# Sequence features to third order, masked attention, and routed plus shared experts

A Trainium2 kernel in raw Bass, and a series of changes to it. Each change is traced through the code, then its result is given.

Each engine runs its own program over 32 tiles of 128 tokens, and semaphores alone order the engines. In iteration i, PE computes attention for tile i, adds up and transposes tile i+1, projects the features of tile i+2 in ten steps through B[1] and B[2], and builds the features of tile i+3 in B[0] and B[3]. `d` does layer norms, softmax and the weighting of the projections, `a` copies PSUM banks out and evaluates `Exp`, and `pool` forms third-order products, adds channels and takes roots. In `project` and `three`, operands are split into a high part and a remainder, and each product is the sum of three matmuls. After the loop the tokens pass a shared expert, and are scattered by expert and passed through the routed experts.

## The inputs

The reference program's inputs, by name, type and shape:

~~~text
x: float32 [64, 64, 7]
L0_tok_W: float32 [128, 4680]
L0_tok_b: float32 [128]
L0_attn_w_qkv: float32 [1536, 128]
L0_attn_u_qkv: float32 [128]
L0_attn_sigma_qkv: float32 []
L0_attn_w_out: float32 [128, 512]
L0_attn_b_out: float32 [128]
L0_attn_u_out: float32 [512]
L0_attn_sigma_out: float32 []
L0_attn_temperature: float32 []
L0_ffn_gate_w: float32 [8, 128]
L0_ffn_w1: float32 [8, 512, 128]
L0_ffn_w2: float32 [8, 128, 512]
L0_ffn_w3: float32 [8, 512, 128]
L0_ffn_sw1: float32 [512, 128]
L0_ffn_sw2: float32 [128, 512]
~~~

## The kernel

This version passes the check below. Parts that the changes do not touch are left out, as marked.

~~~python
from contextlib import ExitStack
import concourse.bass as bass
from concourse import mybir
F32 = mybir.dt.float32
F32R = mybir.dt.float32r
BF16 = mybir.dt.bfloat16
I32 = mybir.dt.int32
U32 = mybir.dt.uint32
ALU = mybir.AluOpType
ACT = mybir.ActivationFunctionType
AX = mybir.AxisListType.X
P = 128
SEQS, LEN, CHANNELS = 64, 64, 8
TILES = SEQS * LEN // P
DIM = 128
HEADS, HEAD_DIM = 8, 64
PAIRS = HEADS // 2
INNER = HEADS * HEAD_DIM
EXPERTS, HIDDEN = 8, 512
HC = HIDDEN // P
SORTED = TILES + EXPERTS - 1
ROW = DIM + 1
C2 = CHANNELS * CHANNELS
C3 = C2 * CHANNELS
LOW = 1 + CHANNELS + C2
UC = C3 // P
EPS = 1e-5
NO_TOKEN = 1 << 20
GROUP = 4
GROUPS = TILES // GROUP
FILL = SORTED // 3
SMALL_STEPS, NORM_STEPS, ROUTE_STEPS = 15, 11, 21
SQUARED_STEP = 7
def spread(ap, axis, shape):
    return ap.unsqueeze(axis).to_broadcast(shape)
def build(nc, x_next, x_prev, w_low, w_high, tok_b, wqkv_t, wqkv, u_qkv, wout_t, wout, u_out, b_out,
          scalars, gate_t, w13_t, w2_t, sw1_t, sw2_t, square, mask_c, steps, out):
    with ExitStack() as ctx:
        def sb(name, shape, dt=F32):
            return ctx.enter_context(nc.sbuf_tensor(name, shape, dt))
        def sem(name):
            return ctx.enter_context(nc.semaphore(name))
        x2T_dram = nc.dram_tensor("x2_columns", [P, TILES * P], F32, kind="Internal").ap()
        sorted_rows = nc.dram_tensor("sorted_rows", [SORTED * P, ROW], F32, kind="Internal").ap()
# ... lines 45 to 52 left out
        def parts(flat, *sizes):
            at = 0
            for size in sizes:
                yield flat[:, at:at + size]
                at += size
# ... lines 58 to 177 left out
        B = [ctx.enter_context(nc.psum_tensor(f"bank{n}", [P, 512], F32)) for n in range(8)]
# ... lines 179 to 251 left out
            def spill(t):
                sp.wait_ge(x2T_sb, t + 1)
                sp.dma_start(x2T_dram[:, bass.ds(t * P, P)], x2t[:]).then_inc(x2T_sent, 16)
            def load_group(g):
                sp.dma_start(xg_in[:, g % 2, :], x2T_dram[:, g * GROUP * P:(g + 1) * GROUP * P]) \
                    .then_inc(xg_loaded[g % 2], 16)
# ... lines 258 to 287 left out
        def _(pool):
# ... lines 289 to 294 left out
            G = nc.gpsimd
            def level3(s, first=False):
                if not first:
                    pool.wait_ge(u4_psum, s)
                shape = [P, 1, C2, CHANNELS]
                def by3(t):
                    return t[:].rearrange("p (o a c) -> p o a c", o=1, c=CHANNELS)
                G.tensor_tensor(by3(e3), spread(low[:, bass.ds(s, 1), 1 + CHANNELS:LOW], 3, shape),
                                spread(v[:, bass.ds(s, 1), :], 2, shape), ALU.mult)
                G.tensor_tensor(by3(g4), spread(g3[:, bass.ds(s, 1), :], 3, shape),
                                spread(vh[:, bass.ds(s, 1), :], 2, shape), ALU.mult).then_inc(e3_ready, 1)
            def add_channels(s):
                pool.wait_ge(z_sb, 2 * s + 2)
                G.tensor_tensor(z4[:], z[:, 0:4, :], z[:, 4:8, :], ALU.add).then_inc(tree, 1)
                pool.wait_ge(tree, 3 * s + 1)
                G.tensor_tensor(z4[:, 0:2, :], z4[:, 0:2, :], z4[:, 2:4, :], ALU.add).then_inc(tree, 1)
                pool.wait_ge(tree, 3 * s + 2)
                G.tensor_tensor(z1[:], z4[:, 0, :], z4[:, 1, :], ALU.add).then_inc(tree, 1)
            def root(n, done, t):
                pool.wait_ge(done, 3 * t + 3)
                G.tensor_tensor(rstd[:, n, 1:2], rstd[:, n, 0:1], powers[:, 0:1], ALU.pow) \
                    .then_inc(rooted[n], 1)
            def iteration(i, f, u, acc):
                if acc:
                    root(0, ln1, i + 1)
                if f:
                    level3(i + 3)
                root(1, ln2, i)
                if u:
                    add_channels(i + 2)
            pool.wait_ge(small, SMALL_STEPS)
            level3(0, True)
            pool.wait_ge(norm_step, SQUARED_STEP)
            G.tensor_tensor(fac[:, 2:4], fac[:, 2:4], powers[:, 1:2].to_broadcast([P, 2]), ALU.pow) \
                .then_inc(norm_root, 1)
            level3(1)
            add_channels(0)
            root(0, ln1, 0)
            level3(2)
            add_channels(1)
            with pool.Fori(0, TILES - 3) as i:
                iteration(i, True, True, True)
            iteration(TILES - 3, False, True, True)
            iteration(TILES - 2, False, False, True)
            iteration(TILES - 1, False, False, False)
            nc.gpsimd.iota(x2[:, :, DIM:ROW].bitcast(I32), pattern=[[P, TILES], [1, 1]], base=0,
                           channel_multiplier=1).then_inc(ids_written, 1)
            pool.wait_ge(pos_ready, 1)
            pool.wait_ge(x2_kept, TILES)
            pool.wait_ge(ids_written, 1)
            for t in range(TILES):
                nc.gpsimd.indirect_dma_start(
                    out=sorted_rows[:, :], out_offset=bass.IndirectOffsetOnAxis(ap=pos[:, t:t + 1], axis=0),
                    in_=x2[:, t, :], in_offset=None).then_inc(scattered, 16)
            for g in range(GROUPS):
                pool.wait_ge(out_sent[g], 16)
            for j in range(SORTED):
# ... lines 352 to 359 left out
        def _(a):
            A = nc.scalar
# ... lines 362 to 367 left out
            for n in range(2):
                A.copy(vow[:, 0, n * 512:(n + 1) * 512], B[5 - 5 * n][:]).then_inc(ww_hi, 1)
            a.wait_ge(ld_sn, 80)
            A.activation(fac[:, 0:1], scal[:, 2:3], ACT.Exp).then_inc(exp_temp, 1)
            def low_features(s, first=False):
                if not first:
                    a.wait_ge(u4_psum, s)
                A.copy(low_tile[:], low[:, bass.ds(s, 1), :].rearrange("p o a -> p (o a)")).then_inc(low_ready, 1)
            def features_hi(s):
                a.wait_ge(u4_psum, s + 1)
                A.copy(uth[:].rearrange("p c t -> p (c t)"), B[0][:]).then_inc(u4_hi, 1)
                A.copy(lowth[:], B[3][0:LOW, 0:P]).then_inc(u4_hi, 1)
            def x_hi(t):
                a.wait_ge(xT_psum, t + 1)
                A.copy(xTh[:], B[3][:, 2 * P:3 * P]).then_inc(xT_hi, 1)
                A.copy(xT[:], B[3][:, 2 * P:3 * P]).then_inc(xT_hi, 1)
            def x2_transposed(t, first=False):
                a.wait_ge(x2T_psum, t + 1)
                if not first:
                    a.wait_ge(x2T_sent, 16 * t)
                A.copy(x2t[:], B[4][:, 0:P]).then_inc(x2T_sb, 1)
            def keep_x2(t):
                a.wait_ge(x2_ready, t + 1)
                A.copy(x2[:, bass.ds(t, 1), 0:DIM].rearrange("p o d -> p (o d)"), x2n[:]).then_inc(x2_kept, 1)
            def iteration(i, f, acc, prev=True, second=False):
                for n in range(2):
                    a.wait_ge(g_psum, 2 * i + (n + 1))
                    A.activation(xqk[:, 2 * n:2 * n + 2].rearrange("p c s h q -> p (c s h q)"), B[5 + n][:],
                                 ACT.Copy, scale=fac[:, 1:2]).then_inc(g_sb, 1)
                for n in range(2):
                    a.wait_ge(vo_psum, 2 * i + (n + 1))
                    A.copy(xvo[:, 4 * n:4 * n + 4, :].rearrange("p h d -> p (h d)"), B[7 - 2 * n][:]) \
                        .then_inc(vo_sb, 1)
                if f:
                    low_features(i + 3)
                if prev:
                    keep_x2(i - 1)
                a.wait_ge(shifted, i + 1)
                A.activation(prob[:], prob[:], ACT.Exp).then_inc(exp_done, 1)
                if acc:
                    x_hi(i + 1)
                a.wait_ge(p_psum, i + 1)
                A.copy(pz[0:LEN, :, :, 0, :],
                       B[6][0:LEN, :].rearrange("k (c h q) -> k c h q", c=PAIRS, h=2)).then_inc(pA_sb, 1)
                if prev:
                    x2_transposed(i - 1, second)
                if f:
                    features_hi(i + 3)
# ... lines 416 to 436 left out
            def x_group_hi(g, k, first=False):
                if not first:
                    a.wait_ge(up_psum, (g - 1) * HC)
                a.wait_ge(xg_loaded[k], (g - k) * 8 + 16)
                A.copy(xgh[:, k, :], xg_in[:, k, :]).then_inc(xg_hi, 1)
            def gelus(g, k, first=False):
                if not first:
                    a.wait_ge(down_psum, g - 1)
                for c in range(HC):
                    a.wait_ge(up_psum, g * HC + (c + 1))
                    A.activation(gelu[k][c], B[c][:], ACT.Gelu).then_inc(gelu_done, 1)
# ... lines 448 to 459 left out
            def silu(j, k):
                a.wait_ge(eu_psum, j + 1)
                nc.scalar.activation(act[:, k, :], B[1 + 2 * k][:], ACT.Silu).then_inc(silu_done, 1)
            def rows_transposed(j, k):
                a.wait_ge(rT_psum, j + 1)
                nc.scalar.copy(rowsT[:, k, :], B[0][:, 0:P]).then_inc(rT_sb, 1)
            def result(j, k, reused=True):
                a.wait_ge(ed_psum, j + 1)
                if reused:
                    a.wait_ge(y_sent[k], (j - k) * 8)
                nc.scalar.copy(y[:, k, :], B[6][:, 0:DIM]).then_inc(y_done, 1)
# ... lines 471 to 487 left out
        def _(d):
            V = nc.vector
            d.wait_ge(ld_x, 32)
            n_small = 0
            def step(ins):
                nonlocal n_small
                ins.then_inc(small, 1)
                n_small += 1
                d.wait_ge(small, n_small)
            lev = [P, TILES, CHANNELS, CHANNELS]
            def outer(out_, left, right):
                return V.tensor_tensor(out_.rearrange("p t (a c) -> p t a c", c=CHANNELS), spread(left, 3, lev),
                                       spread(right, 2, lev), ALU.mult)
# ... lines 501 to 524 left out
            def remainder(out_, x_, hi, done):
                return V.tensor_tensor(out_, x_, hi.bitcast(F32), ALU.subtract).then_inc(done, 1)
            for c in range(UC):
                d.wait_ge(w_hi, c + 1)
# ... lines 529 to 532 left out
            for n in range(2):
                V.tensor_copy(qkw[:, 4 * n:4 * n + 4, :].rearrange("p h d -> p (h d)"), B[3 + n][:]) \
                    .then_inc(qkw_sb, 1)
            for n in range(2):
                d.wait_ge(ww_hi, n + 1)
                cols = slice(n * 512, (n + 1) * 512)
                remainder(vow[:, 1, cols], B[5 - 5 * n][:], vow[:, 0, cols], ww_lo)
            nq = 3 * INNER // P
            n_norm = 0
            def nstep(ins):
                nonlocal n_norm
                ins.then_inc(norm_step, 1)
                n_norm += 1
                d.wait_ge(norm_step, n_norm)
# ... lines 547 to 549 left out
            nstep(V.tensor_copy(wtwu[:], B[7][:, 0:1 + PAIRS]))
            V.tensor_tensor(sqs[:, 0:nq], wu[:, 0:nq], wu[:, 0:nq], ALU.mult)
            V.tensor_tensor(sqs[:, nq:nq + 1], wu[:, nq:nq + 1], wu[:, nq:nq + 1], ALU.mult)
            nstep(V.tensor_tensor(sqs[:, 16:17 + PAIRS], wtwu[:], wtwu[:], ALU.mult))
            V.reduce_sum(nrm[:, 0:1], sqs[:, 0:nq], axis=AX)
            V.tensor_copy(nrm[:, 1:2], sqs[:, 16:17])
# ... lines 556 to 559 left out
            nstep(V.reciprocal(fac[:, 6:8], sqs[:, 1:4:2]))
            nstep(V.tensor_tensor(fac[:, 2:4], sqs[:, 0:4:2], fac[:, 6:8], ALU.mult))
            d.wait_ge(norm_root, 1)
            nstep(V.tensor_tensor(fac[:, 4:6], fac[:, 2:4], scal[:, 0:2], ALU.mult))
            d.wait_ge(exp_temp, 1)
            nstep(V.tensor_tensor(fac[:, 1:2], fac[:, 4:5], fac[:, 4:5], ALU.mult))
            nstep(V.tensor_tensor(fac[:, 1:2], fac[:, 1:2], fac[:, 0:1], ALU.mult))
            nstep(V.tensor_tensor(fac[:, 6:7], fac[:, 4:5], fac[:, 5:6], ALU.mult))
            assert n_norm == NORM_STEPS
            def one(ap):
                return ap.rearrange("p o c -> p (o c)")
            def carry():
                V.tensor_copy(scrap[:], ones[:, 0:1])
            def layer_norm(n, done, t, src, dst):
                V.bn_stats(stats[:, n, :], src).then_inc(done, 1)
                d.wait_ge(done, 3 * t + 1)
                carry()
                V.bn_aggr(meanvar[:, n, :], stats[:, n, :]).then_inc(done, 1)
                d.wait_ge(done, 3 * t + 2)
                V.tensor_scalar(rstd[:, n, 0:1], meanvar[:, n, 1:2], EPS, None, ALU.add).then_inc(done, 1)
                def finish():
                    d.wait_ge(rooted[n], t + 1)
                    return V.tensor_scalar(dst, src, meanvar[:, n, 0:1], rstd[:, n, 1:2], ALU.subtract, ALU.mult)
                return finish
            def weigh(s, half, first=False):
                cs = slice(half * 4, half * 4 + 4)
                d.wait_ge(y_psum, 2 * s + (half + 1))
                if half == 0 and not first:
                    d.wait_ge(tree, 3 * s - 2)
                V.tensor_tensor(z[:, cs, :], B[1 + half][:].rearrange("p (c d) -> p c d", c=4),
                                spread(v[:, bass.ds(s, 1), cs].rearrange("p o c -> p (o c)"), 2, [P, 4, DIM]),
                                ALU.mult).then_inc(z_sb, 1)
            def tile_h(t):
                return one(h[:, bass.ds(t, 1), :])
            def first_norm(t):
                d.wait_ge(h_psum, t + 1)
                V.tensor_tensor(tile_h(t), B[3][:, P:P + DIM], tokb[:], ALU.add).then_inc(h_read, 1)
                d.wait_ge(h_read, t + 1)
                carry()
                layer_norm(0, ln1, t, tile_h(t), xn[:])().then_inc(xn_ready, 1)
                V.tensor_tensor(tile_h(t), tile_h(t), bout[:], ALU.add).then_inc(h_biased, 1)
            def x_lo(t):
                d.wait_ge(xT_hi, 2 * t + 2)
                remainder(xTl[:], B[3][:, 2 * P:3 * P], xTh[:], xT_lo)
            def features_lo(s):
                d.wait_ge(u4_hi, 2 * s + 2)
                remainder(utl[:].rearrange("p c t -> p (c t)"), B[0][:], uth[:].rearrange("p c t -> p (c t)"),
                          u4_lo)
                remainder(lowtl[:], B[3][0:LOW, 0:P], lowth[:], u4_lo)
            def residual(t):
                d.wait_ge(att_psum, t + 1)
                d.wait_ge(h_biased, t + 1)
                V.scalar_tensor_tensor(tile_h(t), B[7][:, 0:DIM], fac[:, 6:7], tile_h(t), ALU.mult, ALU.add) \
                    .then_inc(h2_done, 1)
            def second_norm(t, first=False):
                if not first:
                    d.wait_ge(x2_kept, t)
                    d.wait_ge(x2T_psum, t)
                d.wait_ge(h2_done, t + 1)
                carry()
                finish = layer_norm(1, ln2, t, tile_h(t), x2n[:])
                return lambda: finish().then_inc(x2_ready, 1)
            def keep_logits(t):
                d.wait_ge(lg_psum, t + 1)
                V.tensor_copy(one(logits[:, bass.ds(t, 1), :]), B[4][:, P:P + EXPERTS]).then_inc(lg_sb, 1)
            def iteration(i, f, u, acc, prev=True):
                if acc:
                    first_norm(i + 1)
                d.wait_ge(s_psum, i + 1)
                sc = B[4][:].rearrange("p (c k) -> p c k", k=LEN)
                V.tensor_reduce(rowmax[:], sc, AX, ALU.max).then_inc(soft, 1)
                d.wait_ge(soft, i + 1)
                V.tensor_tensor(prob[:], sc, spread(rowmax[:], 2, [P, HEADS, LEN]), ALU.subtract) \
                    .then_inc(shifted, 1)
                if u:
                    weigh(i + 2, 0)
                d.wait_ge(exp_done, i + 1)
                V.reduce_sum(rinv[:, 0, :], prob[:], axis=AX).then_inc(summed, 1)
                d.wait_ge(summed, 2 * i + 1)
                V.reciprocal(rinv[:, 1, :], rinv[:, 0, :]).then_inc(summed, 1)
                d.wait_ge(summed, 2 * i + 2)
                V.tensor_tensor(prob[:], prob[:], spread(rinv[:, 1, :], 2, [P, HEADS, LEN]), ALU.mult) \
                    .then_inc(normalised, 1)
                if acc:
                    x_lo(i + 1)
                d.wait_ge(p_psum, i + 1)
                V.tensor_copy(pz[LEN:P, :, :, 1, :],
                              B[6][LEN:P, :].rearrange("k (c h q) -> k c h q", c=PAIRS, h=2)).then_inc(pB_sb, 1)
                if prev:
                    keep_logits(i - 1)
                residual(i)
                finish = second_norm(i, not prev)
                if u:
                    weigh(i + 2, 1)
                finish()
                if f:
                    features_lo(i + 3)
            features_lo(0)
            weigh(0, 0, True)
            weigh(0, 1)
            first_norm(0)
            x_lo(0)
            features_lo(1)
            weigh(1, 0)
            weigh(1, 1)
            features_lo(2)
            d.wait_ge(sw_hi, 1)
            remainder(sw1[:, 1, :], sw1_in, sw1[:, 0, :], sw_lo)
            iteration(0, True, True, True, False)
            with d.Fori(1, TILES - 3) as i:
                iteration(i, True, True, True)
            iteration(TILES - 3, False, True, True)
            iteration(TILES - 2, False, False, True)
            iteration(TILES - 1, False, False, False)
            keep_logits(TILES - 1)
            def x_group_lo(g, k):
                d.wait_ge(xg_hi, g + 1)
                remainder(xgl[k], xg_in[:, k, :], xgh[:, k, :], xg_lo)
# ... lines 678 to 680 left out
            def rstep(ins):
                nonlocal n_route
                ins.then_inc(route, 1)
                n_route += 1
                d.wait_ge(route, n_route)
            te = [P, TILES, EXPERTS]
            d.wait_ge(lg_sb, TILES)
            V.memset(zeros[:], 0.0)
            rstep(V.tensor_reduce(best[:, 0, :], logits[:], AX, ALU.max))
            rstep(V.tensor_tensor(pick[:], logits[:], spread(best[:, 0, :], 2, te), ALU.is_equal))
            rstep(V.tensor_tensor(pick[:], pick[:], spread(rev_expert, 1, te), ALU.mult))
            rstep(V.tensor_reduce(best[:, 1, :], pick[:], AX, ALU.max))
            rstep(V.tensor_tensor(oh[:], spread(rev_expert, 1, te), spread(best[:, 1, :], 2, te), ALU.is_equal))
# ... lines 694 to 696 left out
            rstep(V.tensor_tensor_scan(incl[:].rearrange("p e t -> p (e t)"),
                                       tot[:].rearrange("p e t -> p (e t)"), zeros[:], 0.0, ALU.add, ALU.add))
            last = incl[:, :, TILES - 1]
            start, count, ntiles, end_t, base = (rt[:, n, :] for n in range(5))
            V.memset(start[:, 0:1], 0.0)
            rstep(V.tensor_copy(start[:, 1:EXPERTS], last[:, 0:EXPERTS - 1]))
            rstep(V.tensor_tensor(count, last, start, ALU.subtract))
            rstep(V.tensor_tensor(over[:], spread(count, 2, [P, EXPERTS, TILES]),
                                  spread(tile_edges, 1, [P, EXPERTS, TILES]), ALU.is_gt))
            rstep(V.reduce_sum(ntiles, over[:], axis=AX))
            rstep(V.tensor_tensor_scan(end_t, ntiles, zeros[:, 0:EXPERTS], 0.0, ALU.add, ALU.add))
            rstep(V.tensor_tensor(base, end_t, ntiles, ALU.subtract))
            rstep(V.scalar_tensor_tensor(base, base, float(P), start, ALU.mult, ALU.subtract))
            rstep(V.tensor_tensor(off[:], incl[:], tot[:], ALU.subtract))
            rstep(V.tensor_tensor(off[:], off[:], spread(base, 2, [P, EXPERTS, TILES]), ALU.add))
            rstep(V.tensor_tensor(pick[:], off[:].rearrange("p e t -> p t e"),
                                  B[6][:, 0:TILES * EXPERTS].rearrange("p (t e) -> p t e", e=EXPERTS), ALU.add))
            rstep(V.tensor_tensor(pick[:], pick[:], oh[:], ALU.mult))
            rstep(V.reduce_sum(pos_f[:], pick[:], axis=AX))
            V.tensor_copy(pos[:], pos_f[:]).then_inc(pos_ready, 1)
# ... lines 717 to 721 left out
            def add_shared(g, k):
                d.wait_ge(down_psum, g + 1)
                hg = h[:, bass.ds(g * GROUP, GROUP), :].rearrange("p t d -> p (t d)")
                V.tensor_tensor(hg, hg, B[4 + k][:], ALU.add).then_inc(added, 1)
# ... lines 726 to 735 left out
            def keep_ids(j, k):
                d.wait_ge(rows_in[k], (j - k) * 8 + 16)
                V.tensor_copy(ids[:, bass.ds(j, 1)], rows[:, k, DIM:ROW].bitcast(U32)).then_inc(id_kept, 1)
            def gate(j, k):
                d.wait_ge(silu_done, j + 1)
                V.tensor_tensor(hid[:, k, :], act[:, k, :], B[2 + 2 * k][:], ALU.mult).then_inc(hid_done, 1)
            def hidden_transposed(j, k):
                d.wait_ge(hT_psum, j + 1)
                V.tensor_copy(hidT[:, k, :, :].rearrange("p c t -> p (c t)"), B[5][:]).then_inc(hT_sb, 1)
# ... lines 745 to 759 left out
        def _(pe):
            T = nc.tensor
            def mm(out_, lhsT, rhs, start=True, stop=True):
                return T.matmul(out_, lhsT, rhs, start=start, stop=stop)
            def col(c, n=P):
                return slice(c * n, (c + 1) * n)
            def place(hd):
                return hd % 2 * PAIRS + hd // 2
            pe.wait_ge(ld_c, 64)
            pe.wait_ge(small, 1)
            mm(B[1][:, 0:TILES * CHANNELS], before, v[:].rearrange("p t c -> p (t c)")).then_inc(s1_psum, 1)
            pe.wait_ge(small, 3)
            per = 512 // C2
            for n in range(TILES // per):
                last = mm(B[2 + n][:], before, e2[:, n * per:(n + 1) * per, :].rearrange("p t c -> p (t c)"))
            last.then_inc(s2_psum, 1)
            pe.wait_ge(ld_sn, 80)
            pe.wait_ge(ld_att, 64)
            pe.wait_ge(small, SMALL_STEPS)
            for n in range(2):
                rows_ = slice(n * HEAD_DIM, (n + 1) * HEAD_DIM)
                for c in range(PAIRS):
                    last = mm(B[3 + n][:, col(c)], wqkv_sb[rows_, c, :], wqkv_sb[rows_, PAIRS + c, :])
                last.then_inc(ww_psum, 1)
            for n in range(2):
                rows_ = slice(n * HEAD_DIM, (n + 1) * HEAD_DIM)
                for c in range(PAIRS):
                    last = mm(B[5 - 5 * n][:, col(c)], wqkv_sb[rows_, 2 * PAIRS + c, :], woutT[rows_, c, :])
                last.then_inc(ww_psum, 1)
            nq = 3 * INNER // P
            for c in range(nq):
                mm(B[6][:, c:c + 1], wqkvT_in[:, col(c)], uq[:])
            for c in range(PAIRS):
                last = mm(B[6][:, nq:nq + 1], woutT[:, c, :], uo[:, c:c + 1], c == 0, c == PAIRS - 1)
            last.then_inc(norm_mm, 1)
            pe.wait_ge(norm_step, 1)
            for c in range(nq):
                mm(B[7][:, 0:1], wqkv_sb[:, c, :], wu[:, c:c + 1], c == 0, c == nq - 1)
            for c in range(PAIRS):
                last = mm(B[7][:, 1 + c:2 + c], wout_sb[:, col(c)], wu[:, nq:nq + 1])
            last.then_inc(norm_mm, 1)
            pe.wait_ge(norm_step, 4)
            mm(B[6][:, 32:36], ones, nrm[:]).then_inc(norm_mm, 1)
            def features(s, part, read=True):
                if part == 0:
                    pe.wait_ge(e3_ready, s + 1)
                for c in range(2 * part, 2 * part + 2):
                    T.matmul(B[0][:, col(c)], g4[:, col(c)], ident, is_transpose=True, start=True, stop=False)
                    mm(B[0][:, col(c)], e3[:, col(c)], before, False, True)
                if part == 1:
                    pe.wait_ge(low_ready, s + 1)
                    if read:
                        pe.wait_ge(xT_lo, s - 1)
                    T.transpose(B[3][0:LOW, 0:P], low_tile[:], ident).then_inc(u4_psum, 1)
            def project(s, lo, hi, first=False):
                if lo == 0:
                    if not first:
                        pe.wait_ge(z_sb, 2 * s)
                    pe.wait_ge(u4_hi, 2 * s + 2)
                    pe.wait_ge(u4_lo, 2 * s + 2)
                for n in range(lo, hi):
                    half_, c = divmod(n, UC + 1)
                    bank, cols = B[1 + half_][:], col(half_, 512)
                    if c < UC:
                        uh, ul, wh_, wl_ = uth[:, c, :], utl[:, c, :], whigh[:, 0, c, cols], whigh[:, 1, c, cols]
                    else:
                        uh, ul, wh_, wl_ = lowth[:], lowtl[:], wlow[:, 0, cols], wlow[:, 1, cols]
                    mm(bank, uh, wh_, c == 0, False)
                    mm(bank, uh, wl_, False, False)
                    last = mm(bank, ul, wh_, False, c == UC)
                    if c == UC:
                        last.then_inc(y_psum, 1)
            def accumulate(s):
                pe.wait_ge(tree, 3 * s + 3)
                mm(B[3][:, P:P + DIM], upto, z1[:]).then_inc(h_psum, 1)
            def x_columns(t):
                pe.wait_ge(xn_ready, t + 1)
                T.transpose(B[3][:, 2 * P:3 * P], xn[:], ident).then_inc(xT_psum, 1)
            def three(out_, lhs, rhs):
                mm(out_, lhs[0], rhs[0], True, False)
                mm(out_, lhs[0], rhs[1], False, False)
                return mm(out_, lhs[1], rhs[0], False, True)
            def x2_columns(t):
                pe.wait_ge(x2_ready, t + 1)
                T.transpose(B[4][:, 0:P], x2n[:], ident).then_inc(x2T_psum, 1)
            def router(t):
                pe.wait_ge(x2T_sb, t + 1)
                mm(B[4][:, P:P + EXPERTS], x2t[:], gateT[:]).then_inc(lg_psum, 1)
            def iteration(i, f, u, acc, prev=True):
                x = (xTh[:], xTl[:])
                pe.wait_ge(xT_hi, 2 * i + 2)
                if prev:
                    pe.wait_ge(vo_sb, 2 * i)
                for hd in range(HEADS):
                    by_pair = B[5 + hd // 4][:].rearrange("p (c s h q) -> p c h s q", c=2, s=2, h=2)
                    last = mm(by_pair[:, hd // 2 % 2, hd % 2, :, :], qkw[:, place(hd), :], xT[:])
                    if hd % 4 == 3:
                        last.then_inc(g_psum, 1)
                pe.wait_ge(xT_lo, i + 1)
                if prev:
                    pe.wait_ge(h2_done, i)
                three(B[7][:], x, [vow[:, n, 0:512] for n in range(2)]).then_inc(vo_psum, 1)
                if u:
                    project(i + 2, 0, 2)
                if acc:
                    accumulate(i + 1)
                pe.wait_ge(g_sb, 2 * i + 1)
                three(B[5][:], x, [vow[:, n, 512:] for n in range(2)]).then_inc(vo_psum, 1)
                pe.wait_ge(g_sb, 2 * i + 2)
                T.matmul(B[4][:], ident_b[:], mask[:], start=True, stop=False)
                for c in range(PAIRS):
                    for s in range(2):
                        last = mm(B[4][:, col(2 * c + s, LEN)],
                                  xqk[:, c, s, :, :].rearrange("p h q -> p (h q)"),
                                  xT[:, col(s, LEN)], False, c == PAIRS - 1 and s == 1)
                last.then_inc(s_psum, 1)
                if u:
                    project(i + 2, 2, 5)
                if acc:
                    x_columns(i + 1)
                if u:
                    project(i + 2, 5, 7)
                pe.wait_ge(normalised, i + 1)
                for c in range(PAIRS):
                    last = T.transpose(B[6][:, col(c)], prob[:, 2 * c:2 * c + 2, :].rearrange("p s k -> p (s k)"),
                                       ident)
                last.then_inc(p_psum, 1)
                if prev:
                    x2_columns(i - 1)
                if u:
                    project(i + 2, 7, 9)
                pe.wait_ge(vo_sb, 2 * i + 2)
                pe.wait_ge(pA_sb, i + 1)
                pe.wait_ge(pB_sb, i + 1)
                for hd in range(HEADS):
                    last = mm(B[7][:, 0:DIM], pz[:, hd // 2, hd % 2, :, :].rearrange("k s q -> k (s q)"),
                              xvo[:, place(hd), :], hd == 0, hd == HEADS - 1)
                last.then_inc(att_psum, 1)
                if prev:
                    router(i - 1)
                if u:
                    project(i + 2, 9, 10)
                if f:
                    features(i + 3, 0)
                    features(i + 3, 1)
            pe.wait_ge(consts_cast, 2)
            pe.wait_ge(norm_step, 5)
            pe.wait_ge(ww_lo, 2)
            pe.wait_ge(qkw_sb, 2)
            features(0, 0)
            features(0, 1, False)
            pe.wait_ge(w_lo, UC + 1)
            project(0, 0, 10, True)
            accumulate(0)
            x_columns(0)
            features(1, 0)
            pe.wait_ge(xT_lo, 1)
            features(1, 1, False)
            project(1, 0, 10)
            features(2, 0)
            features(2, 1)
            iteration(0, True, True, True, False)
            with pe.Fori(1, TILES - 3) as i:
                iteration(i, True, True, True)
            iteration(TILES - 3, False, True, True)
            iteration(TILES - 2, False, False, True)
            iteration(TILES - 1, False, False, False)
            pe.wait_ge(lg_sb, TILES - 1)
            x2_columns(TILES - 1)
            router(TILES - 1)
            pe.wait_ge(sw_lo, 1)
            def up(g, k, first=False):
                pe.wait_ge(xg_lo, g + 1)
                for c in range(HC):
                    if not first:
                        pe.wait_ge(gelu_done, g * HC + (c + 1 - HC))
                    three(B[c][:], [sw1[:, n, col(c)] for n in range(2)], (xgh[:, k, :], xgl[k])) \
                        .then_inc(up_psum, 1)
            def down(g, k, first=False):
                pe.wait_ge(gelu_done, (g + 1) * HC)
                if not first:
                    pe.wait_ge(added, g - 1)
                for t in range(GROUP):
                    for c in range(HC):
                        last = mm(B[4 + k][:, col(t)], gelu[k][c][:, col(t)], sw2[:, c, :],
                                  c == 0, c == HC - 1)
                last.then_inc(down_psum, 1)
            up(0, 0, True)
            pe.wait_ge(route, 5)
            mm(B[6][:, 0:TILES * EXPERTS], below, oh[:].rearrange("p t e -> p (t e)"))
            mm(B[7][:, 0:TILES * EXPERTS], ones, oh[:].rearrange("p t e -> p (t e)")).then_inc(rank_psum, 1)
            up(1, 1)
            down(0, 0, True)
# ... lines 953 to 962 left out
            def expert(j):
                return pe.value_load(exp_i[0:1, bass.ds(j, 1)], min_val=0, max_val=EXPERTS - 1)
            def rows_in_columns(j, k, first=False):
                pe.wait_ge(rows_in[k], (j - k) * 8 + 16)
                if not first:
                    pe.wait_ge(rT_sb, j)
                T.transpose(B[0][:, 0:P], rows[:, k, 0:DIM], ident).then_inc(rT_psum, 1)
            def expert_up(j, k, first=False):
                e = expert(j)
                pe.wait_ge(rT_sb, j + 1)
                if not first:
                    pe.wait_ge(hid_done, j - 1)
                mm(B[1 + 2 * k][:], rowsT[:, k, :], w13[:, bass.ds(e, 1), 0:HIDDEN].rearrange("p o i -> p (o i)"))
                mm(B[2 + 2 * k][:], rowsT[:, k, :], w13[:, bass.ds(e, 1), HIDDEN:].rearrange("p o i -> p (o i)")) \
                    .then_inc(eu_psum, 1)
            def hidden_in_columns(j, k, first=False):
                pe.wait_ge(hid_done, j + 1)
                if not first:
                    pe.wait_ge(hT_sb, j)
                for c in range(HC):
                    last = T.transpose(B[5][:, col(c)], hid[:, k, col(c)], ident)
                last.then_inc(hT_psum, 1)
            def expert_down(j, k, first=False):
                e = expert(j)
                pe.wait_ge(hT_sb, j + 1)
                if not first:
                    pe.wait_ge(y_done, j)
                for c in range(HC):
                    last = mm(B[6][:, 0:DIM], hidT[:, k, c, :],
                              w2[:, bass.ds(e, 1), c, :].rearrange("p o d -> p (o d)"), c == 0, c == HC - 1)
                last.then_inc(ed_psum, 1)
            pe.wait_ge(pos_ready, 2)
            pe.wait_ge(added, GROUPS)
# ... lines 996 to 1020 left out
_IN = ["x_next", "x_prev", "w_low", "w_high", "tok_b", "wqkv_t", "wqkv", "u_qkv", "wout_t", "wout", "u_out",
       "b_out", "scalars", "gate_t", "w13_t", "w2_t", "sw1_t", "sw2_t", "square", "mask_c", "steps"]
def kernel(x, L0_tok_W, L0_tok_b, L0_attn_w_qkv, L0_attn_u_qkv, L0_attn_sigma_qkv, L0_attn_w_out,
# ... lines 1024 to 1030 left out
    def tokens(a):
        padded = np.zeros((SEQS, LEN, CHANNELS), np.float32)
        padded[:, :LEN - 1] = a
        return padded.reshape(TILES, P, CHANNELS).transpose(1, 0, 2)
    def on_all(a):
        a = np.asarray(a)
        return np.broadcast_to(a.reshape(1, -1), (P, a.size))
# ... lines 1038 to 1073 left out
    args = [nc.dram_tensor(k, arrays[k].shape, F32, kind="ExternalInput").ap() for k in _IN]
    out = nc.dram_tensor("out", (TILES * P, DIM), F32, kind="ExternalOutput").ap()
# ... lines 1076 to 1079 left out
~~~

## The check

Each version is built for the chip and then run in the instruction-level simulator with its race detector on. The run must end, and the outputs must be finite and agree with the reference within bounds. A version can fail by a data race (a PSUM bank conflict among them), a semaphore race, a deadlock, NaN or inf, wrong values, a read of memory that it has not written, or a refusal by the build. The simulator fills memory that was never written with NaN and refuses most reads of bytes that still belong to an earlier tile.

## Change 1, to the kernel above

~~~diff
--- before.py
+++ after.py
@@ -314,14 +314,13 @@
                 pool.wait_ge(done, 3 * t + 3)
                 G.tensor_tensor(rstd[:, n, 1:2], rstd[:, n, 0:1], powers[:, 0:1], ALU.pow) \
                     .then_inc(rooted[n], 1)
-            def iteration(i, f, u, acc):
+            def iteration(i, f, acc):
                 if acc:
+                    add_channels(i + 1)
                     root(0, ln1, i + 1)
                 if f:
                     level3(i + 3)
                 root(1, ln2, i)
-                if u:
-                    add_channels(i + 2)
             pool.wait_ge(small, SMALL_STEPS)
             level3(0, True)
             pool.wait_ge(norm_step, SQUARED_STEP)
@@ -331,12 +330,11 @@
             add_channels(0)
             root(0, ln1, 0)
             level3(2)
-            add_channels(1)
             with pool.Fori(0, TILES - 3) as i:
-                iteration(i, True, True, True)
-            iteration(TILES - 3, False, True, True)
-            iteration(TILES - 2, False, False, True)
-            iteration(TILES - 1, False, False, False)
+                iteration(i, True, True)
+            iteration(TILES - 3, False, True)
+            iteration(TILES - 2, False, True)
+            iteration(TILES - 1, False, False)
             nc.gpsimd.iota(x2[:, :, DIM:ROW].bitcast(I32), pattern=[[P, TILES], [1, 1]], base=0,
                            channel_multiplier=1).then_inc(ids_written, 1)
             pool.wait_ge(pos_ready, 1)
@@ -577,10 +575,8 @@
                 V.bn_aggr(meanvar[:, n, :], stats[:, n, :]).then_inc(done, 1)
                 d.wait_ge(done, 3 * t + 2)
                 V.tensor_scalar(rstd[:, n, 0:1], meanvar[:, n, 1:2], EPS, None, ALU.add).then_inc(done, 1)
-                def finish():
-                    d.wait_ge(rooted[n], t + 1)
-                    return V.tensor_scalar(dst, src, meanvar[:, n, 0:1], rstd[:, n, 1:2], ALU.subtract, ALU.mult)
-                return finish
+                d.wait_ge(rooted[n], t + 1)
+                return V.tensor_scalar(dst, src, meanvar[:, n, 0:1], rstd[:, n, 1:2], ALU.subtract, ALU.mult)
             def weigh(s, half, first=False):
                 cs = slice(half * 4, half * 4 + 4)
                 d.wait_ge(y_psum, 2 * s + (half + 1))
@@ -596,7 +592,7 @@
                 V.tensor_tensor(tile_h(t), B[3][:, P:P + DIM], tokb[:], ALU.add).then_inc(h_read, 1)
                 d.wait_ge(h_read, t + 1)
                 carry()
-                layer_norm(0, ln1, t, tile_h(t), xn[:])().then_inc(xn_ready, 1)
+                layer_norm(0, ln1, t, tile_h(t), xn[:]).then_inc(xn_ready, 1)
                 V.tensor_tensor(tile_h(t), tile_h(t), bout[:], ALU.add).then_inc(h_biased, 1)
             def x_lo(t):
                 d.wait_ge(xT_hi, 2 * t + 2)
@@ -617,13 +613,13 @@
                     d.wait_ge(x2T_psum, t)
                 d.wait_ge(h2_done, t + 1)
                 carry()
-                finish = layer_norm(1, ln2, t, tile_h(t), x2n[:])
-                return lambda: finish().then_inc(x2_ready, 1)
+                layer_norm(1, ln2, t, tile_h(t), x2n[:]).then_inc(x2_ready, 1)
             def keep_logits(t):
                 d.wait_ge(lg_psum, t + 1)
                 V.tensor_copy(one(logits[:, bass.ds(t, 1), :]), B[4][:, P:P + EXPERTS]).then_inc(lg_sb, 1)
             def iteration(i, f, u, acc, prev=True):
                 if acc:
+                    weigh(i + 1, 1)
                     first_norm(i + 1)
                 d.wait_ge(s_psum, i + 1)
                 sc = B[4][:].rearrange("p (c k) -> p c k", k=LEN)
@@ -648,10 +644,7 @@
                 if prev:
                     keep_logits(i - 1)
                 residual(i)
-                finish = second_norm(i, not prev)
-                if u:
-                    weigh(i + 2, 1)
-                finish()
+                second_norm(i, not prev)
                 if f:
                     features_lo(i + 3)
             features_lo(0)
@@ -661,7 +654,6 @@
             x_lo(0)
             features_lo(1)
             weigh(1, 0)
-            weigh(1, 1)
             features_lo(2)
             d.wait_ge(sw_hi, 1)
             remainder(sw1[:, 1, :], sw1_in, sw1[:, 0, :], sw_lo)
@@ -814,7 +806,7 @@
             def project(s, lo, hi, first=False):
                 if lo == 0:
                     if not first:
-                        pe.wait_ge(z_sb, 2 * s)
+                        pe.wait_ge(z_sb, 2 * s - 1)
                     pe.wait_ge(u4_hi, 2 * s + 2)
                     pe.wait_ge(u4_lo, 2 * s + 2)
                 for n in range(lo, hi):
@@ -861,10 +853,10 @@
                 three(B[7][:], x, [vow[:, n, 0:512] for n in range(2)]).then_inc(vo_psum, 1)
                 if u:
                     project(i + 2, 0, 2)
+                pe.wait_ge(g_sb, 2 * i + 1)
+                three(B[5][:], x, [vow[:, n, 512:] for n in range(2)]).then_inc(vo_psum, 1)
                 if acc:
                     accumulate(i + 1)
-                pe.wait_ge(g_sb, 2 * i + 1)
-                three(B[5][:], x, [vow[:, n, 512:] for n in range(2)]).then_inc(vo_psum, 1)
                 pe.wait_ge(g_sb, 2 * i + 2)
                 T.matmul(B[4][:], ident_b[:], mask[:], start=True, stop=False)
                 for c in range(PAIRS):
@@ -875,19 +867,20 @@
                 last.then_inc(s_psum, 1)
                 if u:
                     project(i + 2, 2, 5)
-                if acc:
-                    x_columns(i + 1)
-                if u:
+                    if acc:
+                        pe.wait_ge(z_sb, 2 * i + 4)
                     project(i + 2, 5, 7)
                 pe.wait_ge(normalised, i + 1)
                 for c in range(PAIRS):
                     last = T.transpose(B[6][:, col(c)], prob[:, 2 * c:2 * c + 2, :].rearrange("p s k -> p (s k)"),
                                        ident)
                 last.then_inc(p_psum, 1)
+                if acc:
+                    x_columns(i + 1)
                 if prev:
                     x2_columns(i - 1)
                 if u:
-                    project(i + 2, 7, 9)
+                    project(i + 2, 7, 8)
                 pe.wait_ge(vo_sb, 2 * i + 2)
                 pe.wait_ge(pA_sb, i + 1)
                 pe.wait_ge(pB_sb, i + 1)
@@ -898,7 +891,7 @@
                 if prev:
                     router(i - 1)
                 if u:
-                    project(i + 2, 9, 10)
+                    project(i + 2, 8, 10)
                 if f:
                     features(i + 3, 0)
                     features(i + 3, 1)
@@ -915,6 +908,7 @@
             features(1, 0)
             pe.wait_ge(xT_lo, 1)
             features(1, 1, False)
+            pe.wait_ge(z_sb, 2)
             project(1, 0, 10)
             features(2, 0)
             features(2, 1)
~~~

The change moves the second half of `weigh` and all of `add_channels` for tile i + 1 into iteration i, splits PE's `z_sb` wait in two, and issues `x_columns(i + 1)` after the `prob` transposes. Two things are to be checked: whether `project` overwrites B[1] and B[2] only after `weigh` has read each, and whether the new order across PE, `d`, `a` and `pool` contains no circular wait.

`weigh(s, 0)` reads B[1] and raises `z_sb` to 2s+1; `weigh(s, 1)` reads B[2] and raises it to 2s+2. VectorE's queue is strict FIFO (the Trainium skill, "PSUM — Partial Sum Buffer"). In iteration i, `project` writes B[1] after `pe.wait_ge(z_sb, 2 * s - 1)` with s = i+2, which is 2i+3, the count that tile i+1's first half gives. Step 5 is the first into B[2], and `pe.wait_ge(z_sb, 2 * i + 4)` stands before it. In the prologue `pe.wait_ge(z_sb, 2)` covers both banks. Each overwrite follows its read.

The second half of `weigh` for tile i+1 needs `y_psum` at 2i+4, from PE work before iteration i. It feeds `add_channels`, `accumulate` and `first_norm` for that tile. `d` then needs `s_psum` and step 4, both issued before PE waits for `normalised`. After the `prob` transposes PE issues `x_columns(i + 1)` and only then waits for `pA_sb` and `pB_sb`; `x_hi` and `x_lo`, ahead of those two copies, find their transpose issued. No wait points to work behind itself.

Verdict: it passes the check.

Result: the version passed the check.

## Change 2, on top of change 1

~~~diff
--- before.py
+++ after.py
@@ -844,7 +844,7 @@
                     pe.wait_ge(vo_sb, 2 * i)
                 for hd in range(HEADS):
                     by_pair = B[5 + hd // 4][:].rearrange("p (c s h q) -> p c h s q", c=2, s=2, h=2)
-                    last = mm(by_pair[:, hd // 2 % 2, hd % 2, :, :], qkw[:, place(hd), :], xT[:])
+                    last = mm(by_pair[:, hd // 2 % 2, hd % 2, :, :], qkw[:, hd, :], xT[:])
                     if hd % 4 == 3:
                         last.then_inc(g_psum, 1)
                 pe.wait_ge(xT_lo, i + 1)
@@ -858,6 +858,8 @@
                 if acc:
                     accumulate(i + 1)
                 pe.wait_ge(g_sb, 2 * i + 2)
+                if prev:
+                    pe.wait_ge(lg_sb, i - 1)
                 T.matmul(B[4][:], ident_b[:], mask[:], start=True, stop=False)
                 for c in range(PAIRS):
                     for s in range(2):
@@ -886,13 +888,14 @@
                 pe.wait_ge(pB_sb, i + 1)
                 for hd in range(HEADS):
                     last = mm(B[7][:, 0:DIM], pz[:, hd // 2, hd % 2, :, :].rearrange("k s q -> k (s q)"),
-                              xvo[:, place(hd), :], hd == 0, hd == HEADS - 1)
+                              xvo[:, hd, :], hd == 0, hd == HEADS - 1)
                 last.then_inc(att_psum, 1)
                 if prev:
                     router(i - 1)
                 if u:
                     project(i + 2, 8, 10)
                 if f:
+                    pe.wait_ge(h_read, i + 2)
                     features(i + 3, 0)
                     features(i + 3, 1)
             pe.wait_ge(consts_cast, 2)
~~~

The change indexes `qkw` and `xvo` by `hd` instead of `place(hd)`, and adds PE waits on `lg_sb` before the mask matmul and on `h_read` before `features`. Two things are to be checked: whether scores and values in each head slot still belong to the same head, and whether `lg_sb` and `h_read` reach the awaited counts without PE work queued behind those waits.

The setup multiplies rows `rows_` of half n in chunk c, and the copies put the result at index 4n+c of `qkw`. Column block 4n+c of `vow` comes from the same half and chunk, and the copies from B[7] and B[5] keep that index in `xvo`. Equal indices therefore mean one head. Slot `hd` writes its scores under pair `hd // 2`, half `hd % 2`, and `pz[:, hd // 2, hd % 2, :, :]` reads that slot. The change uses index `hd` on both sides, `hd` still covers all eight, and all eight products sum into `B[7][:, 0:DIM]`. Only the order of heads in the sum differs.

`keep_logits(i - 2)` raises `lg_sb` to i-1. `d` issues it in iteration i-1 and it needs `router(i - 2)`, issued by PE in iteration i-1; for i = 1 the awaited count is 0. `first_norm(i + 1)` raises `h_read` to i+2 before `xn_ready` reaches i+2, and PE has already waited for that `xn_ready` in `x_columns(i + 1)`. Both waits rest on earlier PE work.

Verdict: it passes the check.

Result: the version passed the check.

## Change 3, on top of change 1

~~~diff
--- before.py
+++ after.py
@@ -858,6 +858,8 @@
                 if acc:
                     accumulate(i + 1)
                 pe.wait_ge(g_sb, 2 * i + 2)
+                if prev:
+                    pe.wait_ge(lg_sb, i - 1)
                 T.matmul(B[4][:], ident_b[:], mask[:], start=True, stop=False)
                 for c in range(PAIRS):
                     for s in range(2):
@@ -904,10 +906,12 @@
             pe.wait_ge(w_lo, UC + 1)
             project(0, 0, 10, True)
             accumulate(0)
+            pe.wait_ge(h_read, 1)
+            features(1, 0)
+            features(1, 1, False)
+            pe.wait_ge(u4_hi, 4)
+            pe.wait_ge(u4_lo, 4)
             x_columns(0)
-            features(1, 0)
-            pe.wait_ge(xT_lo, 1)
-            features(1, 1, False)
             pe.wait_ge(z_sb, 2)
             project(1, 0, 10)
             features(2, 0)
~~~

The change adds an `lg_sb` wait before the mask matmul and, in PE's prologue, issues both parts of `features` for tile 1 and waits on `u4_hi` and `u4_lo` before `x_columns(0)`. Two things are to be checked: whether `u4_hi` and `u4_lo` can reach 4 before `x_columns(0)` is issued, and whether `lg_sb` can reach i - 1 before iteration i's mask matmul.

Each `features_lo` call raises `u4_lo` by two, so a count of 4 needs `features_lo(1)`. On `d` the prologue order is `first_norm(0)`, `x_lo(0)`, `features_lo(1)`. `first_norm(0)` gives `h_read` 1, so PE's first new wait is met. `x_lo(0)` then waits for `xT_hi` at 2, which `x_hi(0)` on `a` raises, and `x_hi(0)` waits for `xT_psum` at 1. Only `x_columns(0)` raises that, and PE now holds it behind `pe.wait_ge(u4_hi, 4)` and `pe.wait_ge(u4_lo, 4)`.

The circle closes: PE needs `features_lo(1)`, which needs `x_lo(0)`, then `x_hi(0)`, then `x_columns(0)` behind PE's own pair of waits. `u4_lo` stays at 2, so wherever `a` issues `features_hi(1)`, PE cannot pass both waits.

For the other place, `keep_logits(i - 2)` raises `lg_sb` to i-1 in iteration i-1 on `d`, fed by `router(i - 2)` in PE's iteration i-1. That wait would hold nothing up, but PE stops in the prologue and never reaches it.

Verdict: it deadlocks.

Result: the version deadlocked.

~~~text
DeadlockException: Deadlock detected!
simulate(): machine quiescent with 17 timeline(s) still parked — deadlock:
  core 0 I-1053: parked on SemWait { wait: SyncWait { sync_type: semaphore, id: 145, ant_name: Some("xT_hi"), wait_mode: sem_ge_imm, wait_value: Some(2), wait_reg: None }, receive_overhead_ns: 7 }
  core 0 I-1055: parked on DeviceAcquire { device: Engine { engine: DVE, component: WAIT_STAGE }, role: OTHER, parts: DeviceParts { mask: 65535, mode: 0 } }
  core 0 I-1056: parked on DeviceAcquire { device: Engine { engine: DVE, component: WAIT_STAGE }, role: OTHER, parts: DeviceParts { mask: 65535, mode: 0 } }
  core 0 I-1058: parked on DeviceAcquire { device: Engine { engine: DVE, component: WAIT_STAGE }, role: OTHER, parts: DeviceParts { mask: 65535, mode: 0 } }
[cut]
~~~

## Change 4, on top of change 2

~~~diff
--- before.py
+++ after.py
@@ -895,7 +895,6 @@
                 if u:
                     project(i + 2, 8, 10)
                 if f:
-                    pe.wait_ge(h_read, i + 2)
                     features(i + 3, 0)
                     features(i + 3, 1)
             pe.wait_ge(consts_cast, 2)
~~~

The change removes PE's wait for `h_read` at i + 2 ahead of the two `features(i + 3, ...)` calls in `iteration`. Two things are to be checked: whether the remaining waits order the transpose into B[3] after `first_norm(i + 1)` has read that bank, and whether they order the writes to B[0] after `features_hi(i + 2)` and `features_lo(i + 2)` have read it.

`first_norm(i + 1)` reads `B[3][:, P:P + DIM]` and raises `h_read` to i+2. `d.wait_ge(h_read, t + 1)` then stops `d` until that read is complete, and only later work raises `xn_ready` to i+2. PE's `x_columns(i + 1)`, earlier in the same iteration, waits for that `xn_ready`. Part 1 of `features` also waits for `xT_lo` at s-1, which is i+2, and `x_lo(i + 1)` comes after `first_norm(i + 1)` on `d`. The transpose into `B[3][0:LOW, 0:P]` follows the read by two separate waits.

`features_hi(i + 2)` and `features_lo(i + 2)` read B[0] and the low columns of B[3], and each raises its semaphore by two, to 2i+6. Every `iteration` with `f` true also has `u` true, so `project(i + 2, 0, 2)` has run before `features`. At `lo == 0` it waits for `u4_hi` and `u4_lo` at `2 * s + 2`, which for s = i+2 is 2i+6. Both banks have been read when `features(i + 3, 0)` begins.

Verdict: it passes the check.

Result: the version passed the check.
